# A change to a kernel

A Trainium2 kernel in raw Bass. Each change is traced through the code before it is run; then its result is given, and at the end why.

## The inputs

From the reference program:

~~~python
kernel_name = 'mk_adaln_d1_jaxref_r2_1b9895'
_drawn_inputs = setup_inputs
def setup_inputs(seed: int=0):
    np.random.seed(seed)
    _w = jnp.asarray
    def _L0_attn_setup():
        import jax, jax.numpy as jnp
        import numpy as np
        B, T, C, H = (2, 512, 512, 16)
        D = C // H
        EPS = 1e-06
        key = jax.random.key(seed)
        k1, k2, k3, k4, k5 = jax.random.split(key, 5)
        s = 0.02
        return {'x': jax.random.normal(k1, (B, T, C), dtype=jnp.float32), 'w_qkv': jax.random.normal(k2, (3 * C, C), dtype=jnp.float32) * s, 'b_qkv': jax.random.normal(k3, (3 * C,), dtype=jnp.float32) * s, 'w_out': jax.random.normal(k4, (C, C), dtype=jnp.float32) * s, 'b_out': jax.random.normal(k5, (C,), dtype=jnp.float32) * s}
    _L0_attn_in = _L0_attn_setup()
    def _L0_ffn_setup():
        import jax, jax.numpy as jnp
        import numpy as np
        DIM = 512
        HIDDEN = 1536
        SCALE = 1.0 / 127.0
        def _dequant(w_int, dtype):
            return w_int.astype(dtype) * jnp.asarray(SCALE, dtype)
        key = jax.random.key(seed)
        k_x, k_g, k_u, k_d = jax.random.split(key, 4)
        x = jax.random.normal(k_x, (4, 1024, DIM), dtype=jnp.float32)
        w_gate = jax.random.randint(k_g, (HIDDEN, DIM), -127, 128, dtype=jnp.int32)
        w_up = jax.random.randint(k_u, (HIDDEN, DIM), -127, 128, dtype=jnp.int32)
        w_down = jax.random.randint(k_d, (DIM, HIDDEN), -127, 128, dtype=jnp.int32)
        return {'x': x, 'w_gate': w_gate, 'w_up': w_up, 'w_down': w_down}
    _L0_ffn_in = _L0_ffn_setup()
    _L0_c = _w((lambda *s: np.random.randn(*s).astype(np.float32) * 0.05)(1, 512))
    _L0_wmod = _w((lambda *s: np.random.randn(*s).astype(np.float32) * 0.05)(512, 6 * 512) * 512 ** (-0.5))
    _d = {'L0_attn_x': _L0_attn_in['x'], 'L0_attn_w_qkv': _L0_attn_in['w_qkv'], 'L0_attn_b_qkv': _L0_attn_in['b_qkv'], 'L0_attn_w_out': _L0_attn_in['w_out'], 'L0_attn_b_out': _L0_attn_in['b_out'], 'L0_ffn_w_gate': _L0_ffn_in['w_gate'], 'L0_ffn_w_up': _L0_ffn_in['w_up'], 'L0_ffn_w_down': _L0_ffn_in['w_down'], 'L0_c': _L0_c, 'L0_wmod': _L0_wmod}
    _x0 = _d['L0_attn_x']
    _d['L0_attn_x'] = jax.random.normal(jax.random.fold_in(jax.random.key(seed), 1), (1, 8192, 512), dtype=_x0.dtype)
    del _x0
    return _d
def setup_inputs(seed=0):
    import zlib
    import numpy as np
    out = dict(_drawn_inputs(seed))
    spreads = {}
    factors = {'L0_attn_w_qkv': 8.0, 'L0_attn_b_qkv': 8.0, 'L0_attn_w_out': 8.0, 'L0_attn_b_out': 8.0}
    for name, (base, spread) in spreads.items():
        noise = np.random.default_rng([zlib.crc32(name.encode()), seed]).standard_normal(out[name].shape)
        drawn = base * np.exp(spread * noise) if base else spread * noise
        out[name] = jnp.asarray(drawn.astype(out[name].dtype))
    for name, factor in factors.items():
        out[name] = (out[name] * factor).astype(out[name].dtype)
    return out
~~~

## The kernel

This version passes the check below. Parts that the changes do not touch are left out, as marked.

~~~python
from contextlib import ExitStack
import concourse.bass as bass
from concourse import mybir
F32 = mybir.dt.float32
F32R = mybir.dt.float32r
I32 = mybir.dt.int32
ALU = mybir.AluOpType
ACT = mybir.ActivationFunctionType
P = 128
HD = 32
HG = P // HD
HV = HD + 1
LN_EPS = 1e-5
ATTN_EPS = 1e-6
# ... lines 15 to 21 stand in the diff
    wd_t = w_ffn[2 * C * F:3 * C * F].rearrange("(k p n) -> p k n", p=P, n=C)
    KC = C // P
    KF = F // P
    H = C // HD
    GV = HG * HV
    CH = P
    TB = 2 * CH
    NB = T // TB
    NT = 4
# ... lines 31 to 36 stand in the diff
    w_pieces = w_ffn.rearrange("(n p c) -> n p c", p=P, c=NP)
    x_blocks = x.rearrange("(n t p) c -> n p t c", p=P, t=2)
    x_chunks = x.rearrange("(n p) c -> n p c", p=P)
# ... lines 40 to 45 stand in the diff
            return ctx.enter_context(nc.semaphore(name))
        base = (nc.sbuf_base + 63) // 64 * 64
        top = [base]
        def at(name, shape, dtype, offset):
            return nc.alloc_sbuf_tensor_at(name, shape, dtype, offset=offset)
        def sb(name, shape, dtype):
            n = 4
            for s in shape[1:]:
                n *= s
            t = at(name, shape, dtype, top[0])
            top[0] += (n + 31) // 32 * 32
            return t
        ident = sb("ident", (P, P), F32)
        mod_cols = sb("mod_cols", (P, 4 * KC), F32)
        gb_rows = sb("gb_rows", (P, C), F32)
# ... lines 61 to 68 left out
        wqkv_h = sb("wqkv_h", (P, KC, 3 * C), F32R)
        wqkv_l = sb("wqkv_l", (P, KC, 3 * C), F32R)
        wu = at("wu", (P, KC, F), F32R, wqkv_at)
        wd = at("wd", (P, KF, C), F32R, wqkv_at + KC * F * 4)
        wout_h = sb("wout_h", (P, KC, C), F32R)
        wout_l = sb("wout_l", (P, KC, C), F32R)
        wu_full = at("wu_full", (P, KC, F), F32, wqkv_at)
# ... lines 76 to 87 stand in the diff
        hf = sb("hf", (P, KC, TB), F32)
        hh = sb("hh", (P, KC, TB), F32R)
        hl = sb("hl", (P, KC, TB), F32R)
        e_part = sb("e_part", (P, 2, 2, TB), F32)
# ... lines 92 to 96 left out
        k_h = sb("k_h", (P, KC, CH), F32R)
        k_l = sb("k_l", (P, KC, CH), F32R)
        masked = sb("masked", (P, KC, HG, CH), F32)
        state = sb("state", (P, KC, GV), F32)
# ... lines 101 to 108 stand in the diff
        bqk_cols = sb("bqk_cols", (P, 2 * KC), F32)
# ... lines 110 to 125 stand in the diff
        x1b = [sb("x1b0", (P, NT, C), F32), None]
        x1n = sb("x1n", (P, NT, C), F32)
# ... lines 128 to 140 left out
        assert top[0] <= nc.sbuf_usable_end
        bank = [ctx.enter_context(nc.psum_tensor(f"bank{b}", (P, 512), F32)) for b in range(8)]
        state_bank = bank[4:6]
# ... lines 144 to 168 stand in the diff
        x_loaded = [sem("x_loaded0"), sem("x_loaded1")]
        bn_done = sem("bn_done")
# ... lines 171 to 173 left out
        xn_ready = sem("xn_ready")
        x_turned = sem("x_turned")
        hf_ready = sem("hf_ready")
# ... lines 177 to 179 left out
        qk_read = sem("qk_read")
# ... lines 181 to 183 left out
        k_rows_ready = sem("k_rows_ready")
        v_done = sem("v_done")
        v_ready = sem("v_ready")
        pads_cleared = sem("pads_cleared")
# ... lines 188 to 196 left out
        state_ready = sem("state_ready")
# ... lines 198 to 241 left out
        def phase2_blocks(eng, step):
            step(0, 0, 0, True, True)
            with eng.Fori(0, (NF - 2) // 2) as j:
                step(2 * j + 1, j, 1, False, True)
                step(2 * j + 2, j + 1, 0, False, True)
# ... lines 247 to 270 stand in the diff
            def step(i, half, parity, first, has_x, has_proj):
                if not first:
                    sp.wait_ge(piece_read, 2 * i)
                sp.dma_start(piece[:], w_pieces[i]).then_inc(piece_loaded, 16)
                if has_x:
                    sp.wait_ge(xn_ready, 2 * i + 2)
                    sp.dma_start(xb[:, parity], x_blocks[i + 2]).then_inc(x_loaded[parity], 16)
                if not has_proj:
                    sp.wait_ge(xn_ready, 2 * NB)
                    sp.dma_start(x1b[0][:], x1_blocks[0]).then_inc(x1_loaded[0], 16)
                for c in range(2):
                    if not first:
                        sp.wait_ge(x1_stored[c], 16 * i)
                    sp.dma_start(xres[:, c], x_chunks[2 * i + c]).then_inc(xres_loaded[c], 16)
                    if c == 1:
# ... lines 286 to 291 stand in the diff
            sp.wait_ge(x1_stored[1], 16 * NB)
            sp.dma_start(x1b[1][:], x1_blocks[1]).then_inc(x1_loaded[1], 16)
            def fstep(b, half, parity, first, has_next):
                sp.wait_ge(y_ready, NT * b + NT)
                sp.dma_start(out_blocks[b], y[:]).then_inc(y_stored, 16)
            def fstep_load(b, parity):
                sp.dma_start(x1b[parity][:], x1_blocks[b + 2]).then_inc(x1_loaded[parity], 16)
# ... lines 299 to 309 left out
            sp.wait_ge(y_stored, 16 * NF)
        @block.gpsimd
        def _(pool):
# ... lines 313 to 318 left out
            pool.memset(masked[:, 0], 0.0).then_inc(consts_ready, 1)
            pool.wait_ge(consts_ready, 1)
            pool.affine_select(out=ident[:], in_=ident[:], compare_op=ALU.not_equal, fill=1.0, base=0,
                               pattern=[[-1, P]], channel_multiplier=1)
            pool.affine_select(out=causal[:], in_=causal[:], compare_op=ALU.is_ge, fill=0.0, base=0,
                               pattern=[[1, CH]], channel_multiplier=-1).then_inc(consts_ready, 1)
            def rstd_of(m):
                pool.wait_ge(stats_ready, 2 * m + 2)
                pool.tensor_tensor(var_eps[:, 0:2], mean_var[:, 0:2, 1], eps_cols[:, 0:2], ALU.add).then_inc(var_ready, 1)
                pool.wait_ge(var_ready, m + 1)
# ... lines 329 to 348 stand in the diff
                pool.tensor_tensor(var_eps[:], mean_var[:, :, 1], eps_cols[:], ALU.add).then_inc(f_var, 1)
                pool.wait_ge(f_var, b + 1)
                pool.tensor_tensor(rstd[:], var_eps[:], neg_half[:], ALU.pow).then_inc(f_rstd, 1)
            f_rstd_of(0)
# ... lines 353 to 358 stand in the diff
            with pool.Fori(1, NF) as b:
                f_rstd_of(b)
# ... lines 361 to 376 stand in the diff
                for u in range(2):
                    act.wait_ge(x_turned, u + 1)
                    for q in range(2):
                        k = 2 * u + q
                        act.activation(hf[:, k], ring[u][:, q * TB:(q + 1) * TB], ACT.Identity,
                                       bias=mod_cols[:, k:k + 1],
                                       scale=mod_cols[:, KC + k:KC + k + 1]).then_inc(hf_ready, 1)
            def elu(n, g, b):
                act.wait_ge(qk_done, 4 * n + g + 1)
                if g >= 2:
                    act.wait_ge(qk_ready, 4 * n + g - 1)
                for s in range(2):
                    act.activation(e_part[:, g % 2, s], ring[b][:, s * TB:(s + 1) * TB], ACT.Relu,
                                   bias=neg_bqk_cols[:, s * KC + g:s * KC + g + 1], scale=-1.0)
                for s in range(2):
                    last = act.activation(r_part[:, g % 2, s], ring[b][:, s * TB:(s + 1) * TB], ACT.Relu,
                                          bias=bqk_cols[:, s * KC + g:s * KC + g + 1])
# ... lines 394 to 403 stand in the diff
                    rows = slice(HD * j, HD * (j + 1))
                    act.activation(qpad_h[rows, :, j], qk[rows, parity, :, 0, c * CH:(c + 1) * CH], ACT.Copy)
                act.activation(k_h[:], qk[:, parity, :, 1, c * CH:(c + 1) * CH], ACT.Copy).then_inc(pad_h_ready, 1)
            def ctx_split(chunk, c, b):
# ... lines 408 to 424 stand in the diff
                if has_proj:
                    elu(i + 1, 0, 1)
                act.wait_ge(scores_done, 8 * i + 4)
                spread_high(2 * i + 1, parity, 1)
                if has_proj:
# ... lines 430 to 439 stand in the diff
                if has_x:
                    turn_in(i + 2)
            phase1_blocks(act, step)
            ctx_split(2 * NB - 1, 1, 0)
            def f_turn_in(b, pair):
                for k in (2 * pair, 2 * pair + 1):
# ... lines 446 to 448 left out
                    act.activation(gf[:, k % 2], bank[turn_bank[k]][:], ACT.Identity,
                                   bias=mod_cols[:, 2 * KC + k:2 * KC + k + 1],
                                   scale=mod_cols[:, 3 * KC + k:3 * KC + k + 1]).then_inc(f_mod, 1)
# ... lines 452 to 457 left out
            def hid_split(b, k):
# ... lines 459 to 461 left out
                act.activation(hid_h[:, k % 4], hid[:, k % 2], ACT.Copy).then_inc(hid_h_ready, 1)
# ... lines 463 to 475 left out
        def _(dve):
# ... lines 477 to 484 left out
            def normalise2(m, parity):
# ... lines 486 to 488 left out
                for t in range(2):
                    dve.tensor_scalar(xn[:, t], xb[:, parity, t], mean_var[:, t, 0:1], rstd[:, t:t + 1],
                                      ALU.subtract, ALU.mult).then_inc(xn_ready, 1)
# ... lines 492 to 500 left out
            def elu_sum(n, g, parity):
                dve.wait_ge(elu_parts, 4 * n + g + 1)
                dve.tensor_tensor(qk[:, parity, g], e_part[:, g % 2], r_part[:, g % 2], ALU.add)\
                   .then_inc(qk_ready, 1)
# ... lines 505 to 515 left out
            def spread_low(chunk, parity, c):
                dve.wait_ge(pad_h_ready, chunk + 1)
                for j in range(HG):
                    rows = slice(HD * j, HD * (j + 1))
                    dve.tensor_tensor(qpad_l[rows, :, j], qk[rows, parity, :, 0, c * CH:(c + 1) * CH],
                                      qpad_h[rows, :, j].bitcast(F32), ALU.subtract)
                dve.tensor_tensor(k_l[:], qk[:, parity, :, 1, c * CH:(c + 1) * CH], k_h[:].bitcast(F32),
                                  ALU.subtract).then_inc(pad_l_ready, 1)
            def context(chunk):
                dve.wait_ge(context_done, chunk + 1)
                half_h = H // 2
                for u in range(2):
                    rows = bank[u][:, 0:half_h * HV].rearrange("p (h e) -> p h e", e=HV)
# ... lines 529 to 535 left out
                for u in range(2):
                    rows = bank[u][:, 0:half_h * HV].rearrange("p (h e) -> p h e", e=HV)
# ... lines 538 to 542 left out
            def mask_state():
                for u in range(2):
                    last = dve.tensor_tensor(state[:, 2 * u:2 * u + 2],
                                             state_bank[u][:, 0:2 * GV].rearrange("p (g e) -> p g e", g=2),
                                             head_mask[:].unsqueeze(1).broadcast_to((P, 2, GV)), ALU.mult)
                last.then_inc(state_ready, 1)
            def ctx_low(chunk, c, b):
                dve.wait_ge(ctx_h_ready, chunk + 1)
                dve.tensor_tensor(ctx_l[:, c], ring[b][:, :].rearrange("p (k t) -> p k t", k=KC),
                                  ctx_h[:, c].bitcast(F32), ALU.subtract).then_inc(ctx_l_ready, 1)
            def add_residual(chunk, c, b):
                dve.wait_ge(out_done, chunk + 1)
                dve.wait_ge(xres_ready, chunk + 1)
                dve.tensor_tensor(xres[:, c], ring[b][:], xres[:, c], ALU.add).then_inc(x1_ready, 1)
# ... lines 557 to 564 left out
            def weights_held():
                dve.wait_ge(ends_ready, 2 * NB + 1)
                dve.tensor_scalar(w_held[:, 0:1], w_ends[:, 0:1], W_HELD, None, ALU.is_le).then_inc(bounds_ready, 1)
                dve.tensor_scalar(w_held[:, 1:2], w_ends[:, 1:2], -W_HELD, None, ALU.is_ge).then_inc(bounds_ready, 1)
                dve.wait_ge(bounds_ready, 2)
                dve.tensor_tensor(w_held[:, 2:3], w_held[:, 0:1], w_held[:, 1:2], ALU.mult).then_inc(held_ready, 1)
# ... lines 571 to 578 left out
            def f_normalise(b, parity):
# ... lines 580 to 584 left out
                for t in range(NT):
                    dve.tensor_scalar(x1n[:, t], x1b[parity][:, t], mean_var[:, t, 0:1], rstd[:, t:t + 1],
                                      ALU.subtract, ALU.mult).then_inc(f_norm, 1)
            steps = [0]
            def link(ins):
                steps[0] += 1
                ins.then_inc(setup_step, 1)
                dve.wait_ge(setup_step, steps[0])
            link(dve.memset(head_mask[:], 0.0))
            dve.memset(w_ends[:], 0.0).then_inc(ends_ready, 1)
# ... lines 595 to 654 stand in the diff
                if not first:
                    ctx_low(2 * i - 1, 1, 0)
                if has_proj:
                    elu_sum(i + 1, 0, other)
# ... lines 659 to 682 left out
                if has_proj:
                    spread_low(2 * i + 2, other, 0)
                if has_x:
# ... lines 686 to 691 stand in the diff
                mask_state()
                if has_x:
# ... lines 694 to 698 left out
            dve.tensor_copy(count[0:1, :], bank[3][0:1, 0:1]).then_inc(count_ready, 1)
# ... lines 700 to 719 left out
            def scale_down(b):
# ... lines 721 to 723 left out
                for t in range(NT):
                    dve.tensor_tensor(y[:, t], bank[t][:], gb_rows[:], ALU.mult).then_inc(scaled, 1)
            def add_x1(b, parity):
                for t in range(NT):
                    dve.wait_ge(scaled, NT * b + t + 1)
                    dve.tensor_tensor(y[:, t], y[:, t], x1b[parity][:, t], ALU.add).then_inc(y_ready, 1)
            f_split(0, 0, 0)
            f_split(0, 0, 1)
            def fstep(b, half, parity, first, has_next):
                other = 1 - parity
                hidden(b, 0)
                for k in range(KF):
# ... lines 736 to 747 left out
                    if k == TURN_AT - 2 and has_next:
                        f_normalise(b + 1, other)
            phase2_blocks(dve, fstep)
            scale_down(NF - 1)
# ... lines 752 to 774 stand in the diff
            ws = (wqkv_h, wqkv_h, wqkv_l)
            def qk_matmul(g, d, b):
# ... lines 777 to 782 left out
            def v_matmul(c, d, b):
                k, q = d // 3, d % 3
                last = pe.matmul(ring[b][:, :], hs[q][:, k, c * CH:(c + 1) * CH], ws[q][:, k, 2 * C:3 * C],
# ... lines 786 to 796 stand in the diff
                pe.wait_ge(pad_l_ready, chunk + 1)
                if not (isinstance(chunk, int) and chunk == 0):
                    pe.wait_ge(ctx_ready, chunk)
# ... lines 800 to 805 left out
            def from_state(chunk, parity, c):
                pe.wait_ge(masked_ready, 4 * chunk + 2)
                pe.wait_ge(state_ready, chunk + 1)
# ... lines 809 to 811 left out
            def context_matmul(chunk, parity, c, n):
                g, j = n // HG, n % HG
                if j == 0:
                    pe.wait_ge(masked_ready, 4 * chunk + g + 1)
# ... lines 816 to 827 left out
            def turn_ctx(chunk, b):
                pe.wait_ge(ctx_ready, chunk + 1)
# ... lines 830 to 832 left out
            def out_matmul(c, d, b):
                k, q = d // 3, d % 3
                last = pe.matmul(ring[b][:, :], (ctx_h, ctx_l, ctx_h)[q][:, c, k], (wout_h, wout_h, wout_l)[q][:, k],
# ... lines 836 to 881 stand in the diff
                if not first:
                    if has_proj:
                        pe.wait_ge(hf_ready, 4 * n + 2)
                    else:
                        pe.wait_ge(k_rows_ready, 2 * i + 2)
# ... lines 887 to 896 left out
                if has_proj:
                    pe.wait_ge(qk_read, 4 * n + 1)
                pe.wait_ge(v_ready, 2 * i + 1)
# ... lines 900 to 904 left out
                if has_proj:
                    pe.wait_ge(qk_read, 4 * n + 2)
                    for d in range(24):
                        qk_matmul(3, d, 0)
                pe.wait_ge(k_rows_ready, 2 * i + 2)
                add_to_state(parity, 0)
                if not first:
                    pe.wait_ge(ctx_l_ready, 2 * i)
                    if has_proj:
                        pe.wait_ge(qk_read, 4 * n + 3)
                    else:
                        pe.wait_ge(x1_ready, 2 * i - 1)
                    for d in range(12):
# ... lines 918 to 924 stand in the diff
                        pe.wait_ge(qk_read, 4 * n + 3)
# ... lines 926 to 929 left out
                    pe.wait_ge(k_rows_ready, 2 * n + 1)
                    for d in range(12):
                        v_matmul(1, d, 0)
                    pe.wait_ge(v_ready, 2 * n + 1)
                elif not first:
                    pe.wait_ge(x1_ready, 2 * i)
# ... lines 936 to 945 stand in the diff
                        out_matmul(0, d, 1)
                add_to_state(parity, 1)
                if has_x:
                    pe.wait_ge(xn_ready, 2 * i + 6)
                    pe.wait_ge(k_rows_ready, 2 * n + 2)
# ... lines 951 to 957 stand in the diff
            pe.wait_ge(x1_ready, 2 * NB - 1)
# ... lines 959 to 961 left out
            pe.matmul(bank[3][0:1, 0:1], w_held[:, 2:3], ones_row[:, 0:1], start=True, stop=True).then_inc(count_done, 1)
# ... lines 963 to 970 left out
            pe.wait_ge(state_ready, 2 * NB + 1)
            f_turn(0, 0)
            f_turn(0, 1)
            pe.wait_ge(wg_loaded, 16)
            pe.wait_ge(wu_loaded, 16)
            def ffn_products(weights, halves):
# ... lines 977 to 992 left out
                def fstep(b, half, parity, first, has_next):
                    pe.wait_ge(f_l, KC * b + KC)
                    for kf in range(KF):
# ... lines 996 to 1010 left out
                        if kf == 2:
                            if first:
                                pe.wait_ge(wd_loaded, 16)
# ... lines 1014 to 1022 left out
            with pe.If(held == P):
                ffn_products((wg, wu, wd), lambda half: half)
# ... lines 1025 to 1031 stand in the diff
    from concourse import mybir as _mybir
    from concourse.bass_utils import run_bass_kernel_spmd as _run
    nc = _bacc.Bacc("TRN2", target_bir_lowering=False, num_devices=1)
    x = _np.asarray(inputs["L0_attn_x"])
    C = x.shape[2]
    b_qkv = _np.asarray(inputs["L0_attn_b_qkv"])
    laid = {
        "x": x.reshape(x.shape[1], x.shape[2]),
        "wqkv_t": _np.asarray(inputs["L0_attn_w_qkv"]).T,
        "b_qk": b_qkv[:2 * C].reshape(2 * C // P, P).T,
        "b_v": b_qkv[2 * C:],
        "wout_t": _np.asarray(inputs["L0_attn_w_out"]).T,
# ... lines 1044 to 1051 stand in the diff
        a = _np.ascontiguousarray(laid[name])
        arrays[f"in_{name}"] = a
        args.append(nc.dram_tensor(f"in_{name}", a.shape, _mybir.dt.from_np(a.dtype), kind="ExternalInput").ap())
# ... lines 1055 to 1058 left out
~~~

## The check

Each version is built for the chip and then run in the instruction-level simulator with its race detector on. The run must end, and the outputs must be finite and agree with the reference within bounds. A version can fail by a data race, a semaphore race, a deadlock, NaN or inf, wrong values, a read of memory that it has not written, or a refusal by the build. The simulator fills memory that was never written with NaN and refuses most reads of bytes that still belong to an earlier tile.

## Change 1, to the kernel above

~~~diff
--- before.py
+++ after.py
@@ -15,7 +15,7 @@
 W_SCALE = 1.0 / 127.0
 W_HELD = 4096.0
 AX = mybir.AxisListType.X
-def adaln_block(nc, x, wqkv_t, b_qk, b_v, wout_t, b_out, w_ffn, c_in, wmod, out):
+def adaln_block(nc, x, wqkv_t, b_qk, b_v, wout_t, b_out, w_ffn, c_in, wmod_t, out):
     T, C = x.shape
     F = w_ffn.shape[0] // 3 // C
     wg_t, wu_t = (w_ffn[i * C * F:(i + 1) * C * F].rearrange("(k p n) -> p k n", p=P, n=F) for i in (0, 1))
@@ -31,6 +31,7 @@
     FB = NT * P
     NF = T // FB
     assert NB % 2 == 0 and NB >= 6 and NF % 2 == 0 and KC == 4 and KF % 2 == 0
+    MID = 1
     TURN_AT = KF - 4
     turn_bank = (6, 7, 4, 5)
     NP = 3 * C * F // (NB * P)
@@ -40,6 +41,7 @@
     x1_dram = nc.dram_tensor("x1_dram", (T, C), F32, kind="Internal").ap()
     x1_chunks = x1_dram.rearrange("(n p) c -> n p c", p=P)
     x1_blocks = x1_dram.rearrange("(n t p) c -> n p t c", p=P, t=NT)
+    gates_dram = nc.dram_tensor("gates_dram", (2, C), F32, kind="Internal").ap()
     out_blocks = out.rearrange("(n t p) c -> n p t c", p=P, t=NT)
     with ExitStack() as ctx:
         def sem(name):
@@ -76,12 +78,13 @@
         wd_full = at("wd_full", (P, KF, C), F32, wqkv_at + KC * F * 4)
         stage_at = top[0]
         stage_w = sb("stage_w", (P, KC, 3 * C), F32)
-        stage_m = sb("stage_m", (P, KC, 2 * C), F32)
+        stage_m = sb("stage_m", (P, 2, KC, C), F32)
+        stage_m2 = at("stage_m2", (P, 3, KC, C), F32, stage_at)
         wg = at("wg", (P, KC, F), F32R, stage_at)
         wg_full = at("wg_full", (P, KC, F), F32, stage_at)
         qpad_h = at("qpad_h", (P, KC, HG, CH), F32R, stage_at + KC * F * 4)
         qpad_l = at("qpad_l", (P, KC, HG, CH), F32R, stage_at + (KC * F + KC * HG * CH) * 4)
-        assert KC * F + 2 * KC * HG * CH <= (top[0] - stage_at) // 4
+        assert KC * F == KC * 3 * C and HG * CH == C
         phase1_at = top[0]
         xb = sb("xb", (P, 2, 2, C), F32)
         xn = sb("xn", (P, 2, C), F32)
@@ -101,8 +104,12 @@
         ctx_rows = sb("ctx_rows", (P, C), F32)
         den = sb("den", (P, H), F32)
         rden = sb("rden", (P, H), F32)
+        ctx_h_at = top[0]
         ctx_h = sb("ctx_h", (P, 2, KC, CH), F32R)
+        ctx_l_at = top[0]
         ctx_l = sb("ctx_l", (P, 2, KC, CH), F32R)
+        silu_rows = at("silu_rows", (P, C), F32, ctx_h_at + C * 4)
+        products = at("products", (P, C), F32, ctx_l_at + C * 4)
         xres = sb("xres", (P, 2, C), F32)
         causal = sb("causal", (P, CH), F32)
         head_mask = sb("head_mask", (P, GV), F32)
@@ -110,16 +117,14 @@
         neg_bqk_cols = sb("neg_bqk_cols", (P, 2 * KC), F32)
         bv_rows = sb("bv_rows", (P, C), F32)
         gab_rows = sb("gab_rows", (P, C), F32)
-        c_cols = sb("c_cols", (P, KC), F32)
-        silu_c = sb("silu_c", (P, KC), F32)
+        gates = sb("gates", (P, 4, KC), F32)
         ones_row = sb("ones_row", (P, P), F32)
         piece = sb("piece", (P, NP), I32)
         piece_ends = sb("piece_ends", (P, 2), F32)
         w_ends = sb("w_ends", (P, 2), F32)
         w_held = sb("w_held", (P, 3), F32)
         count = sb("count", (P, 1), I32)
-        silu_wide = ctx_rows[:].rearrange("p (k q) -> p k q", k=KC)
-        ga_rows, sgn_rows, abs_rows = (masked[:, j].rearrange("p g t -> p (g t)") for j in (1, 2, 3))
+        ga_rows = masked[:, 1].rearrange("p g t -> p (g t)")
         print("sbuf used", top[0], "of", nc.sbuf_usable_end)
         assert top[0] <= nc.sbuf_usable_end
         top[0] = phase1_at
@@ -144,25 +149,28 @@
         ring = bank[6:8]
         consts_ready = sem("consts_ready")
         c_loaded = sem("c_loaded")
-        biases_loaded = sem("biases_loaded")
-        mod1_loaded = sem("mod1_loaded")
-        wqkv_loaded = sem("wqkv_loaded")
+        bias_cols_loaded = sem("bias_cols_loaded")
+        bias_rows_loaded = sem("bias_rows_loaded")
+        silu_ready = sem("silu_ready")
+        wmod_loaded = [sem(f"wmod_loaded{s}") for s in range(6)]
+        cols_ready = sem("cols_ready")
+        wqkv_loaded = [sem(f"wqkv_loaded{k}") for k in range(KC)]
+        wqkv_h_ready = sem("wqkv_h_ready")
         wqkv_ready = sem("wqkv_ready")
-        silu_ready = sem("silu_ready")
-        wide_ready = sem("wide_ready")
-        cols_done = sem("cols_done")
-        rows_done = sem("rows_done")
+        wqkv_mid_ready = sem("wqkv_mid_ready")
+        wmod_scaled = sem("wmod_scaled")
+        wmod_summed = sem("wmod_summed")
         neg_ready = sem("neg_ready")
-        cols_ready = sem("cols_ready")
+        gab_ready = sem("gab_ready")
+        gates_ready = sem("gates_ready")
+        gates_stored = sem("gates_stored")
+        gates_loaded = sem("gates_loaded")
         wout_loaded = sem("wout_loaded")
-        mod_ga_loaded = sem("mod_ga_loaded")
-        mod2_loaded = sem("mod2_loaded")
-        mod_gb_loaded = sem("mod_gb_loaded")
-        stage_free = sem("stage_free")
+        wout_scaled = sem("wout_scaled")
+        wout_h_ready = sem("wout_h_ready")
+        wout_ready = sem("wout_ready")
+        state_zeroed = sem("state_zeroed")
         setup_step = sem("setup_step")
-        wout_ready = sem("wout_ready")
-        rows_ready = sem("rows_ready")
-        state_zeroed = sem("state_zeroed")
         wg_loaded = sem("wg_loaded")
         wu_loaded = sem("wu_loaded")
         wd_loaded = sem("wd_loaded")
@@ -247,24 +255,36 @@
             step(NF - 1, (NF - 2) // 2, 1, False, False)
         @block.sync
         def _(sp):
-            sp.dma_start(c_cols[:], c_in).then_inc(c_loaded, 16)
-            sp.dma_start(bqk_cols[:], b_qk).then_inc(biases_loaded, 16)
-            sp.dma_start(bv_rows[:], b_v.partition_broadcast(P)).then_inc(biases_loaded, 16)
-            sp.dma_start(gab_rows[:], b_out.partition_broadcast(P)).then_inc(biases_loaded, 16)
+            def load_wmod(s, place, order):
+                rows = wmod_t[s * C:(s + 1) * C].rearrange(order, p=P)
+                sp.dma_start(place, rows).then_inc(wmod_loaded[s], 16)
+            BY_TILE, BY_ROW = "(k p) c -> p k c", "(p k) c -> p k c"
+            sp.dma_start(products[:], c_in.partition_broadcast(P)).then_inc(c_loaded, 16)
             sp.dma_start(xb[:, 0], x_blocks[0]).then_inc(x_loaded[0], 16)
-            sp.dma_start(stage_m[:], wmod.rearrange("(k p) n -> p k n", p=P)[:, :, 0:2 * C])\
-              .then_inc(mod1_loaded, 16)
-            sp.dma_start(stage_w[:], wqkv_t.rearrange("(k p) n -> p k n", p=P)).then_inc(wqkv_loaded, 16)
+            for s in range(2):
+                load_wmod(s, stage_m[:, s], BY_TILE)
+            for k in range(KC):
+                sp.dma_start(stage_w[:, k], wqkv_t[k * P:(k + 1) * P]).then_inc(wqkv_loaded[k], 16)
+                if k == 1:
+                    sp.dma_start(bqk_cols[:], b_qk).then_inc(bias_cols_loaded, 16)
             sp.dma_start(xb[:, 1], x_blocks[1]).then_inc(x_loaded[1], 16)
-            sp.wait_ge(stage_free, 1)
-            sp.dma_start(stage_w[:, :, 0:C], wout_t.rearrange("(k p) n -> p k n", p=P)).then_inc(wout_loaded, 16)
-            sp.dma_start(stage_w[:, :, C:2 * C], wmod.rearrange("(k p) n -> p k n", p=P)[:, :, 2 * C:3 * C])\
-              .then_inc(mod_ga_loaded, 16)
-            sp.dma_start(stage_w[:, :, 2 * C:3 * C], wmod.rearrange("(k p) n -> p k n", p=P)[:, :, 5 * C:6 * C])\
-              .then_inc(mod_gb_loaded, 16)
-            sp.wait_ge(cols_done, 1)
-            sp.dma_start(stage_m[:], wmod.rearrange("(k p) n -> p k n", p=P)[:, :, 3 * C:5 * C])\
-              .then_inc(mod2_loaded, 16)
+            sp.wait_ge(cols_ready, 1)
+            load_wmod(2, stage_m[:, 0], BY_ROW)
+            sp.dma_start(bv_rows[:], b_v.partition_broadcast(P)).then_inc(bias_rows_loaded, 16)
+            sp.dma_start(gab_rows[:], b_out.partition_broadcast(P)).then_inc(bias_rows_loaded, 16)
+            sp.wait_ge(wqkv_ready, KC - 1)
+            sp.wait_ge(wqkv_mid_ready, 1)
+            sp.dma_start(stage_m2[:, 2], wout_t.rearrange("(k p) n -> p k n", p=P)).then_inc(wout_loaded, 16)
+            for s in (3, 4):
+                load_wmod(s, stage_m2[:, s - 3], BY_TILE)
+            def spread_gate(i, rows):
+                sp.wait_ge(gates_ready, i + 1)
+                sp.dma_start(gates_dram[i].rearrange("(p k) -> p k", p=P), gates[:, i]).then_inc(gates_stored, 16)
+                sp.wait_ge(gates_stored, 16 * (i + 1))
+                sp.dma_start(rows, gates_dram[i].partition_broadcast(P)).then_inc(gates_loaded, 16)
+            spread_gate(0, ga_rows)
+            sp.wait_ge(wout_ready, 1)
+            load_wmod(5, stage_m2[:, 2], BY_ROW)
             def store_x1(chunk, c):
                 sp.wait_ge(x1_ready, chunk + 1)
                 sp.dma_start(x1_chunks[chunk], xres[:, c]).then_inc(x1_stored[c], 16)
@@ -286,6 +306,8 @@
                         store_x1(2 * i, 0)
                     elif not first:
                         store_x1(2 * i - 1, 1)
+                if first:
+                    spread_gate(1, gb_rows[:])
             phase1_blocks(sp, step)
             store_x1(2 * NB - 1, 1)
             sp.wait_ge(x1_stored[0], 16 * NB)
@@ -329,20 +351,35 @@
                 pool.tensor_tensor(rstd[:, 0:2], var_eps[:, 0:2], neg_half[:, 0:2], ALU.pow).then_inc(rstd_ready, 1)
             def residual(chunk, loads, c):
                 pool.wait_ge(xres_loaded[c], 16 * loads)
+                if isinstance(chunk, int) and chunk == 0:
+                    pool.wait_ge(gab_ready, 1)
                 pool.tensor_tensor(xres[:, c], xres[:, c], gab_rows[:], ALU.add).then_inc(xres_ready, 1)
+            def scale_wmod(s):
+                pool.wait_ge(wmod_loaded[s], 16)
+                pool.tensor_tensor(stage_m2[:, s - 3], stage_m2[:, s - 3],
+                                   silu_rows[:].unsqueeze(1).broadcast_to((P, KC, C)), ALU.mult).then_inc(wmod_scaled, 1)
             rstd_of(0)
+            pool.wait_ge(wqkv_h_ready, MID + 1)
+            pool.tensor_tensor(wqkv_l[:, MID], stage_w[:, MID], wqkv_h[:, MID].bitcast(F32), ALU.subtract)\
+                .then_inc(wqkv_mid_ready, 1)
             rstd_of(1)
-            pool.wait_ge(rows_ready, 1)
-            pool.dma_start(wg[:], wg_t).then_inc(wg_loaded, 16)
+            pool.wait_ge(silu_ready, 1)
+            scale_wmod(3)
+            scale_wmod(4)
             def step(i, half, parity, first, has_x, has_proj):
                 if not has_proj:
                     pool.wait_ge(v_done, 2 * NB)
                     pool.dma_start(wu[:], wu_t).then_inc(wu_loaded, 16)
                     pool.dma_start(wd[:], wd_t).then_inc(wd_loaded, 16)
+                if first:
+                    scale_wmod(5)
                 residual(2 * i, i + 1, 0)
                 if has_x:
                     rstd_of(i + 2)
                 residual(2 * i + 1, i + 1, 1)
+                if first:
+                    pool.wait_ge(wmod_summed, 3 * KC)
+                    pool.dma_start(wg[:], wg_t).then_inc(wg_loaded, 16)
             phase1_blocks(pool, step)
             def f_rstd_of(b):
                 pool.wait_ge(f_stats, NT * b + NT)
@@ -353,6 +390,8 @@
             pool.wait_ge(count_ready, 1)
             held = pool.value_load(count[0:1, 0:1], min_val=0, max_val=P)
             with pool.If(held != P):
+                for loaded in (wg_loaded, wu_loaded, wd_loaded):
+                    pool.wait_ge(loaded, 16)
                 pool.dma_start(wg_full[:], wg_t).then_inc(full_loaded, 16)
                 pool.dma_start(wu_full[:], wu_t).then_inc(full_loaded, 16)
                 pool.dma_start(wd_full[:], wd_t).then_inc(full_loaded, 16)
@@ -361,16 +400,15 @@
         @block.scalar
         def _(act):
             act.wait_ge(c_loaded, 16)
-            act.activation(silu_c[:], c_cols[:], ACT.Silu).then_inc(silu_ready, 1)
-            act.wait_ge(cols_ready, 1)
-            def turn_in(m):
+            act.activation(silu_rows[:], products[:], ACT.Silu).then_inc(silu_ready, 1)
+            def turn_in(m, banks=ring):
                 for u in range(2):
                     act.wait_ge(x_turned, 2 * m + u + 1)
                     if u == 0:
                         act.wait_ge(hl_ready, 2 * m)
                     for q in range(2):
                         k = 2 * u + q
-                        act.activation(hf[:, k], ring[u][:, q * TB:(q + 1) * TB], ACT.Identity,
+                        act.activation(hf[:, k], banks[u][:, q * TB:(q + 1) * TB], ACT.Identity,
                                        bias=mod_cols[:, k:k + 1],
                                        scale=mod_cols[:, KC + k:KC + k + 1]).then_inc(hf_ready, 1)
             def turn_in_first():
@@ -394,10 +432,10 @@
                 last.then_inc(qk_read, 1)
                 act.wait_ge(qk_read, 4 * n + g + 1)
                 act.activation(e_part[:, g % 2], e_part[:, g % 2], ACT.Exp, scale=-1.0).then_inc(elu_parts, 1)
-            def k_in(n, u, b, parity):
+            def k_in(n, u, from_bank, parity):
                 act.wait_ge(k_turned, 2 * n + u + 1)
                 act.activation(k_rows[:, parity, :, 2 * u:2 * u + 2, :],
-                               ring[b][:, :].rearrange("p (g c d) -> p c g d", g=2, c=2), ACT.Copy)\
+                               from_bank[:, :].rearrange("p (g c d) -> p c g d", g=2, c=2), ACT.Copy)\
                    .then_inc(k_rows_ready, 1)
             def spread_high(chunk, parity, c):
                 for j in range(HG):
@@ -408,17 +446,33 @@
                 act.wait_ge(ctx_turned, chunk + 1)
                 act.activation(ctx_h[:, c], ring[b][:, :].rearrange("p (k t) -> p k t", k=KC), ACT.Copy)\
                    .then_inc(ctx_h_ready, 1)
+            def wqkv_high(k):
+                act.wait_ge(wqkv_loaded[k], 16)
+                act.activation(wqkv_h[:, k], stage_w[:, k], ACT.Copy).then_inc(wqkv_h_ready, 1)
+            wqkv_high(0)
+            act.wait_ge(cols_ready, 1)
             turn_in_first()
-            act.wait_ge(biases_loaded, 48)
+            for k in range(1, KC):
+                wqkv_high(k)
+            act.wait_ge(bias_cols_loaded, 16)
             act.wait_ge(neg_ready, 1)
-            for g in range(4):
+            for g in range(3):
                 elu(0, g, g % 2)
-            k_in(0, 0, 0, 0)
-            k_in(0, 1, 1, 0)
-            turn_in(1)
+            k_in(0, 0, bank[0], 0)
+            elu(0, 3, 1)
+            turn_in(1, bank[2:4])
             act.wait_ge(pads_cleared, 1)
             act.wait_ge(qk_ready, 4)
             spread_high(0, 0, 0)
+            k_in(0, 1, bank[1], 0)
+            act.wait_ge(wout_scaled, 1)
+            act.activation(wout_h[:], stage_m2[:, 2], ACT.Copy).then_inc(wout_h_ready, 1)
+            def sum_wmod():
+                for s, cols in ((3, mod_cols[:, 2 * KC:3 * KC]), (4, mod_cols[:, 3 * KC:4 * KC]), (5, gates[:, 1])):
+                    act.wait_ge(wmod_scaled, s - 2)
+                    for k in range(KC):
+                        act.activation(stage_m2[:, s - 3, k], stage_m2[:, s - 3, k], ACT.Copy,
+                                       accum_out=cols[:, k:k + 1]).then_inc(wmod_summed, 1)
             def step(i, half, parity, first, has_x, has_proj):
                 if not first:
                     ctx_split(2 * i - 1, 1, 0)
@@ -430,10 +484,12 @@
                     elu(i + 1, 1, 0)
                     elu(i + 1, 2, 1)
                     elu(i + 1, 3, 0)
-                    k_in(i + 1, 0, 0, 1 - parity)
+                    k_in(i + 1, 0, ring[0], 1 - parity)
+                if first:
+                    sum_wmod()
                 ctx_split(2 * i, 0, 1)
                 if has_proj:
-                    k_in(i + 1, 1, 0, 1 - parity)
+                    k_in(i + 1, 1, ring[0], 1 - parity)
                     act.wait_ge(scores_done, 8 * i + 8)
                     act.wait_ge(qk_ready, 4 * i + 8)
                     spread_high(2 * i + 2, 1 - parity, 0)
@@ -595,60 +651,65 @@
             for j in range(HG):
                 last = dve.memset(head_mask[HD * j:HD * j + HD, HV * j:HV * j + HV], 1.0)
             link(last)
-            dve.wait_ge(biases_loaded, 48)
-            dve.tensor_scalar(neg_bqk_cols[:], bqk_cols[:], -1.0, None, ALU.mult).then_inc(neg_ready, 1)
+            def modulate(s, wm, cols):
+                dve.wait_ge(wmod_loaded[s], 16)
+                for k in range(KC):
+                    link(dve.scalar_tensor_tensor(out=products[:], in0=wm(k), scalar=1.0, in1=silu_rows[:],
+                                                  op0=ALU.mult, op1=ALU.mult, accum_out=cols[:, k:k + 1]))
+            def gate(i):
+                g, sgn, mag = gates[:, i], gates[:, 2], gates[:, 3]
+                link(dve.tensor_scalar(sgn, g, 0.0, 2.0, ALU.is_ge, ALU.mult))
+                link(dve.tensor_scalar(sgn, sgn, -1.0, None, ALU.add))
+                link(dve.tensor_scalar(mag, g, -1.0, 0.25, ALU.mult, ALU.max))
+                link(dve.tensor_tensor(mag, g, mag, ALU.max))
+                return dve.tensor_tensor(g, sgn, mag, ALU.mult)
+            def wqkv_low(k):
+                dve.wait_ge(wqkv_h_ready, k + 1)
+                dve.tensor_tensor(wqkv_l[:, k], stage_w[:, k], wqkv_h[:, k].bitcast(F32), ALU.subtract)\
+                   .then_inc(wqkv_ready, 1)
             normalise(0, 1, 0)
             dve.wait_ge(silu_ready, 1)
-            dve.wait_ge(consts_ready, 2)
-            for k in range(KC):
-                last = dve.tensor_scalar(silu_wide[:, k], ones_row[:], silu_c[:, k:k + 1], None, ALU.mult)
-            last.then_inc(wide_ready, 1)
+            modulate(0, lambda k: stage_m[:, 0, k], mod_cols[:, 0:KC])
             normalise2(0, 0)
-            dve.wait_ge(cols_done, 1)
-            dve.tensor_copy(mod_cols[:, 0:KC], ring[1][:, 0:KC])
-            dve.tensor_scalar(mod_cols[:, KC:2 * KC], ring[1][:, KC:2 * KC], 1.0, None, ALU.add).then_inc(cols_ready, 1)
-            dve.wait_ge(wqkv_loaded, 16)
-            link(dve.tensor_copy(wqkv_h[:], stage_w[:]))
-            dve.tensor_tensor(wqkv_l[:], stage_w[:], wqkv_h[:].bitcast(F32), ALU.subtract).then_inc(wqkv_ready, 1)
-            dve.wait_ge(wqkv_ready, 1)
-            dve.sem_inc(stage_free, 1)
+            modulate(1, lambda k: stage_m[:, 1, k], mod_cols[:, KC:2 * KC])
+            dve.tensor_scalar(mod_cols[:, KC:2 * KC], mod_cols[:, KC:2 * KC], 1.0, None, ALU.add)\
+               .then_inc(cols_ready, 1)
+            wqkv_low(0)
             split_h(0)
+            dve.memset(qpad_l[:].bitcast(F32), 0.0)
+            wqkv_low(2)
+            wqkv_low(3)
+            dve.wait_ge(bias_cols_loaded, 16)
+            dve.tensor_scalar(neg_bqk_cols[:], bqk_cols[:], -1.0, None, ALU.mult).then_inc(neg_ready, 1)
             normalise(1, 1, 1)
             normalise2(1, 1)
-            dve.wait_ge(biases_loaded, 48)
-            for g in range(4):
-                elu_sum(0, g, 0)
+            modulate(2, lambda k: stage_m[:, 0, k], gates[:, 0])
+            gate(0).then_inc(gates_ready, 1)
+            elu_sum(0, 0, 0)
+            dve.memset(qpad_h[:].bitcast(F32), 0.0).then_inc(pads_cleared, 1)
+            elu_sum(0, 1, 0)
+            elu_sum(0, 2, 0)
+            dve.wait_ge(state_zeroed, 1)
+            mask_state()
+            elu_sum(0, 3, 0)
+            spread_low(0, 0, 0)
+            dve.wait_ge(bias_rows_loaded, 32)
             values(0, 0, 0, 0)
             values(0, 1, 0, 1)
+            dve.wait_ge(gates_loaded, 16)
+            dve.wait_ge(wout_loaded, 16)
+            dve.tensor_tensor(stage_m2[:, 2], stage_m2[:, 2], ga_rows.unsqueeze(1).broadcast_to((P, KC, C)), ALU.mult)\
+               .then_inc(wout_scaled, 1)
+            dve.tensor_tensor(gab_rows[:], gab_rows[:], ga_rows, ALU.mult).then_inc(gab_ready, 1)
             split_h(1)
-            def gate_rows(src):
-                link(dve.tensor_scalar(sgn_rows, src, 0.0, 2.0, ALU.is_ge, ALU.mult))
-                link(dve.tensor_scalar(sgn_rows, sgn_rows, -1.0, None, ALU.add))
-                link(dve.tensor_scalar(abs_rows, src, -1.0, 0.25, ALU.mult, ALU.max))
-                link(dve.tensor_tensor(abs_rows, src, abs_rows, ALU.max))
-            dve.wait_ge(rows_done, 1)
-            dve.memset(qpad_h[:].bitcast(F32), 0.0)
-            dve.memset(qpad_l[:].bitcast(F32), 0.0).then_inc(pads_cleared, 1)
-            gate_rows(bank[0][:])
-            link(dve.tensor_tensor(ga_rows, sgn_rows, abs_rows, ALU.mult))
-            link(dve.tensor_tensor(gab_rows[:], gab_rows[:], ga_rows, ALU.mult))
-            dve.wait_ge(wout_loaded, 16)
-            link(dve.tensor_tensor(stage_w[:, :, 0:C], stage_w[:, :, 0:C],
-                                   ga_rows.unsqueeze(1).broadcast_to((P, KC, C)), ALU.mult))
-            link(dve.tensor_copy(wout_h[:], stage_w[:, :, 0:C]))
-            dve.tensor_tensor(wout_l[:], stage_w[:, :, 0:C], wout_h[:].bitcast(F32), ALU.subtract)\
-               .then_inc(wout_ready, 1)
-            gate_rows(bank[1][:])
-            link(dve.tensor_tensor(gb_rows[:], sgn_rows, abs_rows, ALU.mult))
-            link(dve.tensor_scalar(gb_rows[:], gb_rows[:], W_SCALE, W_SCALE, ALU.mult, ALU.mult))
-            dve.tensor_copy(mod_cols[:, 2 * KC:3 * KC], bank[2][:, 0:KC])
-            dve.tensor_scalar(mod_cols[:, 3 * KC:4 * KC], bank[2][:, KC:2 * KC], 1.0, None, ALU.add)
-            dve.wait_ge(state_zeroed, 1)
-            dve.wait_ge(wout_ready, 1)
-            mask_state()
-            dve.wait_ge(state_ready, 1)
-            dve.sem_inc(rows_ready, 1)
-            spread_low(0, 0, 0)
+            dve.wait_ge(wout_h_ready, 1)
+            dve.tensor_tensor(wout_l[:], stage_m2[:, 2], wout_h[:].bitcast(F32), ALU.subtract).then_inc(wout_ready, 1)
+            def finish_modulation():
+                dve.wait_ge(wmod_summed, 3 * KC)
+                link(dve.tensor_scalar(mod_cols[:, 3 * KC:4 * KC], mod_cols[:, 3 * KC:4 * KC], 1.0, None, ALU.add))
+                link(gate(1))
+                dve.tensor_scalar(gates[:, 1], gates[:, 1], W_SCALE, W_SCALE, ALU.mult, ALU.mult)\
+                   .then_inc(gates_ready, 1)
             def step(i, half, parity, first, has_x, has_proj):
                 other = 1 - parity
                 mask_scores(2 * i)
@@ -686,6 +747,8 @@
                     normalise2(i + 2, parity)
                 add_residual(2 * i, 0, 1)
                 context(2 * i + 1)
+                if first:
+                    finish_modulation()
                 if not has_proj:
                     f_normalise(0, 0)
                 dve.wait_ge(state_done, 2 * i + 2)
@@ -752,23 +815,11 @@
             add_x1(NF - 1, 1)
         @block.tensor
         def _(pe):
-            def mod_columns(out_bank, wm):
-                for s in range(2):
-                    for m in range(KC):
-                        for k in range(KC):
-                            last = pe.matmul(out_bank[:, s * KC + m:s * KC + m + 1],
-                                             wm[:, k, s * C + m * P:s * C + (m + 1) * P], silu_c[:, k:k + 1],
-                                             start=(k == 0), stop=(k == KC - 1))
-                return last
-            def mod_rows(out_bank, wm):
-                for k in range(KC):
-                    last = pe.matmul(out_bank[:, 0:C], silu_wide[:, k], wm[:, k], start=(k == 0), stop=(k == KC - 1))
-                return last
-            def turn_x(m, u):
+            def turn_x(m, u, banks=ring):
                 for q in range(2):
                     for t in range(2):
                         k = 2 * u + q
-                        last = pe.transpose(ring[u][:, q * TB + t * P:q * TB + (t + 1) * P],
+                        last = pe.transpose(banks[u][:, q * TB + t * P:q * TB + (t + 1) * P],
                                             xn[:, t, k * P:(k + 1) * P], ident[:])
                 last.then_inc(x_turned, 1)
             hs = (hh, hl, hh)
@@ -786,11 +837,11 @@
                                  start=(d == 0), stop=(d == 11))
                 if d == 11:
                     last.then_inc(v_done, 1)
-            def turn_k(n, u, b, parity):
+            def turn_k(n, u, to_bank, parity):
                 pe.wait_ge(qk_ready, 4 * n + 2 * u + 2)
                 for q in range(2):
                     for c in range(2):
-                        last = pe.transpose(ring[b][:, (2 * q + c) * P:(2 * q + c + 1) * P],
+                        last = pe.transpose(to_bank[:, (2 * q + c) * P:(2 * q + c + 1) * P],
                                             qk[:, parity, 2 * u + q, 1, c * CH:(c + 1) * CH], ident[:])
                 last.then_inc(k_turned, 1)
             def scores(chunk):
@@ -836,46 +887,40 @@
                                  start=(d == 0), stop=(d == 11))
                 if d == 11:
                     last.then_inc(out_done, 1)
-            pe.wait_ge(silu_ready, 1)
-            pe.wait_ge(mod1_loaded, 16)
-            mod_columns(ring[1], stage_m).then_inc(cols_done, 1)
             pe.wait_ge(consts_ready, 2)
+            for u in range(2):
+                last = pe.matmul(state_bank[u][:, 0:2 * GV], masked[:, 0, 0],
+                                 masked[:, 0].rearrange("p j t -> p (j t)")[:, 0:2 * GV], start=True, stop=True)
+            last.then_inc(state_zeroed, 1)
             pe.wait_ge(xn_ready, 2)
             turn_x(0, 0)
-            pe.wait_ge(cols_ready, 1)
             turn_x(0, 1)
-            pe.wait_ge(wqkv_ready, 1)
             pe.wait_ge(hl_ready, 2)
             pe.wait_ge(hf_ready, 4)
             for g in range(4):
                 if g >= 2:
                     pe.wait_ge(qk_read, g - 1)
                 for d in range(24):
+                    if g == 0 and d < 12 and d % 3 == 0:
+                        k = d // 3
+                        if k == MID:
+                            pe.wait_ge(wqkv_mid_ready, 1)
+                        else:
+                            pe.wait_ge(wqkv_ready, k + (k < MID))
                     qk_matmul(g, d, g % 2)
-            pe.wait_ge(qk_read, 3)
-            turn_k(0, 0, 0, 0)
-            pe.wait_ge(qk_read, 4)
-            turn_k(0, 1, 1, 0)
+                if g == 2:
+                    turn_k(0, 0, bank[0], 0)
+                    pe.wait_ge(xn_ready, 4)
+                    for u in range(2):
+                        turn_x(1, u, bank[2:4])
             for c in range(2):
-                pe.wait_ge(k_rows_ready, c + 1)
+                pe.wait_ge(qk_read, 3 + c)
                 for d in range(12):
                     v_matmul(c, d, c)
-            pe.wait_ge(xn_ready, 4)
-            for u in range(2):
-                pe.wait_ge(v_ready, u + 1)
-                turn_x(1, u)
-            pe.wait_ge(wide_ready, 1)
-            pe.wait_ge(mod_ga_loaded, 16)
-            pe.wait_ge(mod_gb_loaded, 16)
-            pe.wait_ge(mod2_loaded, 16)
-            mod_rows(bank[0], stage_w[:, :, C:2 * C])
-            mod_rows(bank[1], stage_w[:, :, 2 * C:3 * C])
-            mod_columns(bank[2], stage_m).then_inc(rows_done, 1)
-            for u in range(2):
-                last = pe.matmul(state_bank[u][:, 0:2 * GV], masked[:, 0, 0], masked[:, 0].rearrange("p j t -> p (j t)")[:, 0:2 * GV],
-                                 start=True, stop=True)
-            last.then_inc(state_zeroed, 1)
-            pe.wait_ge(rows_ready, 1)
+                if c == 0:
+                    turn_k(0, 1, bank[1], 0)
+            pe.wait_ge(k_rows_ready, 2)
+            pe.wait_ge(hf_ready, 8)
             def step(i, half, parity, first, has_x, has_proj):
                 n, other = i + 1, 1 - parity
                 scores(2 * i)
@@ -918,7 +963,7 @@
                         out_matmul(1, d, 1)
                 if has_proj:
                     pe.wait_ge(qk_read, 4 * n + 4)
-                    turn_k(n, 0, 0, other)
+                    turn_k(n, 0, ring[0], other)
                 scores(2 * i + 1)
                 if has_proj:
                     if first:
@@ -936,10 +981,12 @@
                 turn_ctx(2 * i, 1)
                 if has_proj:
                     pe.wait_ge(v_ready, 2 * n + 2)
-                    turn_k(n, 1, 0, other)
+                    turn_k(n, 1, ring[0], other)
                 from_state(2 * i + 1, parity, 1)
                 pe.wait_ge(v_ready, 2 * i + 2)
                 pe.wait_ge(ctx_l_ready, 2 * i + 1)
+                if first:
+                    pe.wait_ge(wout_ready, 1)
                 for h in range(H):
                     context_matmul(2 * i + 1, parity, 1, h)
                     for d in range(h * 12 // H, (h + 1) * 12 // H):
@@ -951,7 +998,6 @@
                     turn_x(i + 2, 0)
                     pe.wait_ge(x1_ready, 2 * i + 1)
                     turn_x(i + 2, 1)
-            pe.wait_ge(wout_ready, 1)
             phase1_blocks(pe, step)
             turn_ctx(2 * NB - 1, 0)
             pe.wait_ge(ctx_l_ready, 2 * NB)
@@ -1025,7 +1071,7 @@
             with pe.Else():
                 pe.wait_ge(full_loaded, 48)
                 ffn_products((wg_full, wu_full, wd_full), lambda half: half.bitcast(F32))
-_IN_ORDER = ("x", "wqkv_t", "b_qk", "b_v", "wout_t", "b_out", "w_ffn", "c_in", "wmod")
+_IN_ORDER = ("x", "wqkv_t", "b_qk", "b_v", "wout_t", "b_out", "w_ffn", "c_in", "wmod_t")
 def kernel(**inputs):
     import numpy as _np
     import concourse.bacc as _bacc
@@ -1044,8 +1090,8 @@
         "b_out": _np.asarray(inputs["L0_attn_b_out"]),
         "w_ffn": _np.concatenate([_np.asarray(inputs["L0_ffn_" + n]).T.reshape(-1)
                                   for n in ("w_gate", "w_up", "w_down")]),
-        "c_in": _np.asarray(inputs["L0_c"]).reshape(C // P, P).T,
-        "wmod": _np.asarray(inputs["L0_wmod"]),
+        "c_in": _np.asarray(inputs["L0_c"]).reshape(C),
+        "wmod_t": _np.asarray(inputs["L0_wmod"]).T,
     }
     arrays, args = {}, []
     for name in _IN_ORDER:
~~~

### Trace

1. Hunks in order.
- Signature: `wmod` becomes `wmod_t`. `MID = 1`, `gates_dram` (2, C).
- `stage_m` is reshaped to (P,2,KC,C), same bytes. `stage_m2` (P,3,KC,C) is laid at `stage_at`. The assert changes.
- `silu_rows` aliases `ctx_h[:,1]`; `products` aliases `ctx_l[:,1]`; `gates` replaces `c_cols` and `silu_c`.
- Semaphores: per-section `wmod_loaded`, per-k `wqkv_loaded`, `gates_*`, `wout_*`, others.
- sp: new load order, `spread_gate`, waits. pool: MID low half, `scale_wmod`, `wg` load moved, three waits in the If.
- act: silu rows, `wqkv_high`, new prologue order, `wout_h`, `sum_wmod`.
- dve: `modulate`, `gate`, new prologue, `finish_modulation`.
- pe: the modulation matmuls go; state zeroing first; `turn_k` and `turn_x` into banks 0 to 3; waits per k.

2. Bytes, with C=512, F=1536, KC=4. `stage_w` is 4·1536·4 = 24576 B per partition and `stage_m` 16384 B, so the stage has 40960 B. `stage_m2` takes 3·4·512·4 = 24576 B, exactly `stage_w`. `wg` takes KC·F·4 = 24576 B, also that region. `qpad_h` (8192 B) starts at 24576, which is `stage_m[:,0]`; `qpad_l` is `stage_m[:,1]`. The new assert holds: F = 3C and HG·CH = 512 = C.
Growth: `gates` adds 64 B and two 32 B buffers go, so the total is unchanged.

3. Silu source. `products` is loaded with c at 16 on `c_loaded`; act reads it, and `silu_ready` follows. DVE writes `products` in `modulate` after `silu_ready` ≥ 1. `silu_rows` is read by pool in `scale_wmod(5)` and by DVE in `modulate(2)`. Its aliased `ctx_h[:,1]` is first written by `ctx_split(1,1,0)`, in act step 1. Act in step 0 runs `sum_wmod`, which waits `wmod_scaled` 3, after pool's last read. Closed. `products` aliases `ctx_l[:,1]`, written by DVE `ctx_low` of chunk 1, after DVE's own uses, which are linked. Closed.

4. Modulation math. `wmod_t` is wmod.T, (3072, 512); row n holds wmod[:, n]. BY_TILE puts row k·128+p at [p,k]; the sum over c gives column k of partition p, as `mod_cols` needs. BY_ROW puts row p·4+k at [p,k]; gates[p,i,k] is gate p·4+k, and `gates_dram[i].rearrange("(p k) -> p k")` stores it at index 4p+k. Right.
Old section columns: 0 and 1 as shift and scale, 2 ga, 3 and 4 second, 5 gb. Same sections. `gates[:, i]` with shape (P,4,KC) is [P,KC]; `cols[:, k:k+1]` is [P,1].

5. Is `scalar_tensor_tensor` with `accum_out` legal, and does the accumulator start at zero? Form: (in0·1.0)·in1 with a sum along the row. Inputs are fp32 in SBUF from partition 0, so no different quadrants. Which op the accumulator uses cannot be read in the printed lines; the Trainium skill does not say. `link` waits after each. The act Copy with `accum_out` adds results along the free dimension, as the skill's ScalarE tables page states for the accumulator output. Whether an earlier sum carries over is the builder's convention.

6. `wqkv` path. act `wqkv_high(k)` runs k=0 before `cols_ready`, 1..3 after `turn_in_first`. DVE `wqkv_low(0)` waits 1; `wqkv_low(2)` waits 3, `wqkv_low(3)` waits 4. Pool MID waits `wqkv_h_ready` 2. PE for k=0: `wqkv_ready` ≥ 0+1 = 1; k=1: `wqkv_mid_ready`; k=2: ≥ 2+0 = 2; k=3: ≥ 3. Increments are 0, 2, 3 in DVE order. Right. Only d<12 of g=0 waits; d 12..23 use all k, already seen. `d // 3` as k agrees with `v_matmul`'s form, while `qk_matmul`'s body is left out.
Does PE wait for `wqkv_h` itself? Low of k follows high of k. Closed.

7. sp order: `cols_ready` ≥ 1, then section 2 into `stage_m[:,0]`, which DVE read in linked `modulate(0)`. Then `wqkv_ready` ≥ 3 and `wqkv_mid_ready` ≥ 1 before `stage_m2[:,2]`, `[:,0]`, `[:,1]` overwrite `stage_w`. act's reads of `stage_w` end before the lows. Closed.
`qpad_l` memset on DVE lies on `stage_m[:,1]`, read by linked `modulate(1)`; closed. `qpad_h` memset lies on `stage_m[:,0]`, after `modulate(2)`, linked, and so after its load. `pads_cleared` rides on the `qpad_h` memset; the `qpad_l` memset is earlier on the same engine. `spread_low` on DVE writes `qpad_l` later, with the linked waits of `modulate(2)`, on later DVE instructions, in between. act `spread_high` waits `pads_cleared` 1 for `qpad_h`.

8. Masked region. `ga_rows` is `masked[:,1]`; sp writes it in `spread_gate(0)`, with `gates_stored` 16 and then `gates_loaded` 16. PE zeroing reads `masked[:,0]` only after `consts_ready` ≥ 2; pool's count covers memset 1 and affine select 2. `masked[:, 0]` is (P,HG,CH), flattened 512, of which 264 is used. `masked[:,0,0]` is all zero, as before. DVE's `mask_scores(0)` writes `masked[:,1]` after the DVE reads of `ga_rows` in `wout_scaled` and `gab_ready`, with `split_h(1)`'s wait on `hh_ready`, raised by a later DVE copy, in between. `masked[:,0]` is overwritten after `state_zeroed`, waited by DVE. Closed.

9. Semaphore sharing. `gates_loaded` reaches 16 then 32; `gates_stored` 16, 32. The second gate starts after `gates_ready` 2, long after. Does anything wait `gates_loaded` for `gb_rows`? The only read is `scale_down`, in phase 2, whose lines are left out in part; no wait of 32 stands in a printed line. Line list: lines 720-723 of DVE contain `scale_down`'s waits and lines 700-719 lie in between, unchanged text, so they cannot name `gates_loaded`, a new semaphore. So is `gb_rows` ordered?
sp issues `spread_gate(1)` at the end of its step 0, with no later completion wait on it. The reader is DVE in phase 2.

10. Test for an ordering through other edges. The second load into `gb_rows` is a DMA; its only increment is `gates_loaded`. The only waits printed on `gates_loaded` are DVE's 16. The Trainium skill's DMA page says that DMA completions are not FIFO per issuing engine and the ordering a kernel author has is the completion semaphore. Later sp DMAs on the same queue do not complete that order. Could an unchanged line name it? The semaphore is created by this change (`+ gates_loaded`), and the earlier program had no such name, so left-out lines cannot wait on it. Before the change `gb_rows` was written by DVE itself, through `link`, which waits.
Hence `dve.tensor_tensor(y[:, t], bank[t][:], gb_rows[:], ALU.mult)` is ordered after the write of `gb_rows` by nothing formal.

11. Step 9's count rechecked against sp's hunks: after `phase1_blocks` come `x1_stored` waits, no `gates_loaded`. `spread_gate` itself waits only `gates_ready` and `gates_stored`. No tail wait is added either. The read comes a whole phase later, so values would be right in time; a race detector working by semaphores reports it, unless it goes by overlap in time or by queue order.

12. Remaining places. `scale_wmod(5)` waits `wmod_loaded[5]`, loaded after `wout_ready`; `wout_l` read `stage_m2[:,2]`. Pool step 0 reaches it first, before `residual(0)`; DVE `wout_ready` does not need pool beyond `rstd_of(1)` and MID. No cycle. pool `wg` load waits `wmod_summed` 12. act `sum_wmod` sits in step 0 before `ctx_split(0,0,1)`, needing pool scaling 5, which needs `wout_ready` only. DVE `finish_modulation` waits 12, after `context(1)`. sp's `spread_gate(1)` at the end of step 0 blocks the store until DVE's gate; `add_residual(0)` precedes. No cycle.
act prologue: `k_in(0,0)` needs `k_turned` 1, PE after g==2; PE `turn_k(0,0)` needs `qk_ready` 2, from act `elu` 0 and 1, DVE `elu_sum` 0, 1. DVE `modulate(2)` precedes and depends on sp only. `elu(0,3)` needs PE g=3, which needs `qk_read` 2. `turn_x(1)` needs `xn_ready` 4, DVE `normalise2(1)`, which needs pool `rstd_of(1)`. `turn_in(1)` waits `hl_ready` 2, done. PE v needs `qk_read` 3 and 4. PE `hf_ready` 8 comes from act `turn_in(1)`. `mask_state` on DVE needs `state_zeroed`. No cycle. Banks 0 to 3 are first used by scores after PE waits `k_rows_ready` 2 and `hf_ready` 8, closed.

13. Weighing. The first fault that follows from printed lines is the unwaited `gb_rows` load: the new DMA writes it, a phase-2 DVE multiply reads it, and the increments to 32 are never awaited. It holds on every schedule if the detector requires an ordering. The accumulator conventions stay unsettled. The forecast is a data race on `gb_rows`.

Verdict before the run: it fails with a data race (chance of passing: 24 in 100).

### Result

The version passed the check.

## Why change 1 passed

A near version failed with a data race:

~~~text
RaceCondition: Single-core race (core 0)
READ(bv_rows_100) without proper synchronization with prior op WRITE(bv_rows_100) that updates bias_rows_loaded to 16, but this READ only waited on bias_rows_loaded >= 0. The prior op is SDMA packets on HWDGE queue of SP (qSPDynamicHW) engines 0,1,2,3,4,5,6,7,8,9,10,11,12,13,14,15 (#11 on engine 0).
Prior Instruction I-137 :  SP DMACopy out=[dt.float32@bv_rows_100_set:[[512, 128], [1, 512]]] in=[dt.float32@in_b_v_set:[[0, 128], [1, 512]]] queue=qSPDynamicHW mode=Copy oob_is_err=True cce_op=AluOpType.bypass single_packet=False ant_dge_precooked=True  update:S[bias_rows_loaded]+=16
[cut]
~~~

From that version to this one:

~~~diff
--- before.py
+++ after.py
@@ -694,4 +694,5 @@
             elu_sum(0, 3, 0)
             spread_low(0, 0, 0)
+            dve.wait_ge(bias_rows_loaded, 32)
             values(0, 0, 0, 0)
             values(0, 1, 0, 1)
@@ -700,5 +701,4 @@
             dve.tensor_tensor(stage_m2[:, 2], stage_m2[:, 2], ga_rows.unsqueeze(1).broadcast_to((P, KC, C)), ALU.mult)\
                .then_inc(wout_scaled, 1)
-            dve.wait_ge(bias_rows_loaded, 32)
             dve.tensor_tensor(gab_rows[:], gab_rows[:], ga_rows, ALU.mult).then_inc(gab_ready, 1)
             split_h(1)
~~~

The place that could most easily break is the moved bias load. sp now issues `bv_rows` and `gab_rows` only after `cols_ready`, both counting on `bias_rows_loaded`. DVE's `dve.wait_ge(bias_rows_loaded, 32)` stands before `values(0, 0, 0, 0)`. Two DMAs of 16 make 32, so both have landed before the bias is read.

The near version held that wait further down, before the `gab_rows` multiply. Its message names a read of `bv_rows_100` that "only waited on bias_rows_loaded >= 0" against the DMA that brings the count to 16. The reader's id is cut; it is likely in `values`, the only work that the wait was moved across which uses the value bias. The rule is the DMA page's: the full completion count means the data has landed.

`gb_rows` is ordered without a wait for 32. In later steps `xres[:, c]` loads follow on sp's queue, also 128 partitions and thus 16 engines. Pool waits `xres_loaded[c]`, then DVE waits `xres_ready`. The DMA page says an engine's semaphore write lands only after every earlier write from that engine, so a full count covers the earlier `gb_rows` load. That the detector credits this is likely: the version passed and no other order is printed.

On a chip. No chip run of this version is shown, and a pass in the simulator leaves that open.

The trace in hindsight. Step 9 counted rightly that nothing waits for 32 on `gates_loaded`. Steps 10 and 11 went wrong in what they drew from it, and step 13 rested on them. Step 10 said "Later sp DMAs on the same queue do not complete that order." The DMA page's warning concerns a later DMA on fewer engines, its example being k = 1 after k = 16. Here `gates_dram[i].partition_broadcast(P)` into 128 partitions and the `xres` loads both use 16, and the same page's strongly ordered increment gives the order.

The printed `pool.wait_ge(xres_loaded[c], 16 * loads)`, the `xres_ready` increment and `dve.wait_ge(xres_ready, chunk + 1)` complete the chain to DVE. Step 11 left the question of queue order open, yet step 13 treated the fault as the forecast.

No step checked `bias_rows_loaded`, where the near version failed: `bv_rows` is now loaded late, and only the wait for 32 before `values` protects it. Step 5 left the accumulator's start unsettled; the passing run supports it in the simulator only.

To carry over. When loads are moved later, check that each wait stands before the first reader of every buffer it counts. Before calling an unwaited DMA a race, check whether a later DMA on the same queue and on all the same engines is awaited to its full count on a path to the reader.
